# A change to a kernel

A Trainium2 kernel in raw Bass. Each change is traced through the code before it is run; then its result is given, and at the end why.

## The inputs

From the reference program:

~~~python
kernel_name = 'mk_decoder_postln_d1_seqx_r8_706f54'
~~~

The reference program's inputs, by name, type and shape:

~~~text
x: float32 [4, 512, 128]
ctx_1024: float32 [4, 77, 128]
L0_attn_W_in: float32 [642, 128]
L0_attn_conv_w: float32 [384, 1, 4]
L0_attn_conv_b: float32 [384]
L0_attn_A_log: float32 [2]
L0_attn_dt_bias: float32 [2]
L0_attn_D_skip: float32 [2]
L0_attn_W_out: float32 [128, 256]
L0_xattn_Wq: float32 [128, 128]
L0_xattn_bq: float32 [128]
L0_xattn_Wk: float32 [128, 128]
L0_xattn_bk: float32 [128]
L0_xattn_Wv: float32 [128, 128]
L0_xattn_bv: float32 [128]
L0_xattn_Wo: float32 [128, 128]
L0_xattn_bo: float32 [128]
L0_ffn_router_w: float32 [8, 128]
L0_ffn_w1: float32 [8, 256, 128]
L0_ffn_v1: float32 [8, 256, 128]
L0_ffn_w2: float32 [8, 256, 128]
~~~

## The kernel

This version passes the check below. Parts that the changes do not touch are left out, as marked.

~~~python
from contextlib import ExitStack
import numpy as np
import concourse.bass as bass
from concourse import mybir
F32 = mybir.dt.float32
F32R = mybir.dt.float32r
U32 = mybir.dt.uint32
ALU = mybir.AluOpType
ACT = mybir.ActivationFunctionType
AX = mybir.AxisListType
P = 128
NB, L, D = 4, 512, 128
NT = L // P
NS = 64
NC = 3
TAPS = 4
NH = 2
HA, DH, G, J = 16, 8, 4, 4
S = 77
E, FC = 8, 2
U = E * FC
EPS = 1e-5
UNDERFLOW = -110.0
LOG_TERMS = 8
SCALE = float(DH) ** -0.5
CW, CB, ALOG, DTB, DSK, BQ, BK, BV = 0, 12, 15, 17, 19, 21, 25, 29
NSMALL = 30
IDENT, TRI, LAST, ONES, MQ, MK, KEEP, IND, SELC, IOTA = 0, 128, 256, 384, 512, 513, 514, 515, 531, 539
NCST = 547
WZ, WX, WDT = 0, 256, 640
# ... lines 31 to 48 left out
def decoder_kernel(nc, x_feat, x_tok, ctx_feat, small, cst, bo_row, w_in, w_out, wq, wk, wv, wo,
                   router, w1, v1, w2, out):
    with ExitStack() as ctx:
        def sb(name, shape, dt=F32):
            return ctx.enter_context(nc.sbuf_tensor(name, shape, dt))
        def sem(name):
            return ctx.enter_context(nc.semaphore(name))
        xfH = sb("xfH", [P, NB * L], F32R)
        xfL = sb("xfL", [P, NB * L], F32R)
        sm = sb("sm", [P, NSMALL])
        con = sb("con", [P, NCST])
        bo = sb("bo", [P, D])
        winH = sb("winH", [P, 640], F32R)
        winL = sb("winL", [P, 640], F32R)
# ... lines 63 to 71 left out
        ident = con[:, IDENT:IDENT + P]
# ... lines 73 to 76 left out
        sel = sb("sel", [P, HA + E], F32R)
# ... lines 78 to 84 left out
        kst = sb("kst", [P, HA, S], F32R)
# ... lines 86 to 88 left out
        raw = sb("raw", [P, NC, TAPS - 1 + L])
        acc = sb("acc", [P, NC, L])
        xs = sb("xs", [P, NC, L])
        gz = sb("gz", [P, NH, L])
# ... lines 93 to 95 left out
        res = [sb(f"res{k}", [P, NT, D]) for k in range(3)]
        bst = sb("bst", [P, 3, NT, 6])
        mv = sb("mv", [P, 3, NT, 2])
        rstd = sb("rstd", [P, 3, 2, NT])
# ... lines 100 to 102 left out
        qst = sb("qst", [P, G, L], F32R)
# ... lines 104 to 106 left out
        mt = sb("mt", [P, L], F32R)
        pr = sb("pr", [P, 2, J, L])
        rsum = sb("rsum", [P, L])
        att = sb("att", [P, L])
        x2 = sb("x2", [P, NB, NT, D])
        x2H = sb("x2H", [P, L], F32R)
        x2L = sb("x2L", [P, L], F32R)
        lg = sb("lg", [P, 6, NT, E])
# ... lines 115 to 117 left out
        topf = sb("topf", [P, NT, 8])
        stage = sb("stage", [P, 8, L])
        mt_u, mt_h, ye = stage[:, 0:2, :], stage[:, 2:5, :], stage[:, 5:7, :]
        xf = x2[:, :, :, :].rearrange("p b t d -> p (b t d)")
        win = gz[:, :, :].rearrange("p h l -> p (h l)")[:, 0:642]
        wqk = dd
        wkH, wkL, cxH, cxL = qst[:, 0, :], qst[:, 1, :], qst[:, 2, 0:NB * S], qst[:, 3, 0:NB * S]
# ... lines 125 to 137 left out
        F = [ctx.enter_context(nc.psum_tensor(f"front{i}", [P, 512], F32)) for i in range(4)]
        M = [ctx.enter_context(nc.psum_tensor(f"moe{i}", [P, 512], F32)) for i in range(3)]
        Y = ctx.enter_context(nc.psum_tensor("moe_y", [P, 512], F32))
        ld_x, ld_tok, ld_late, ld_ctx, ld_w, ld_c, ld_moe = (sem(n) for n in (
            "ld_x", "ld_tok", "ld_late", "ld_ctx", "ld_w", "ld_c", "ld_moe"))
        c_low, stored = sem("c_low"), sem("stored")
# ... lines 144 to 146 left out
            "keyS", "key_in", "val_p", "val_in", "zero", "sel", "moeH", "moeL", "half")}
        counts = dict(
            proj=5, csb=2, xtT=2, btT=1, gdot=1, upd=2, ydot=2, wout_d=1, x1T=1, qdot=4, tsc=16,
            mT=1, ksc=8, pv=4, wo_d=1, x2T=1, logit=1, ab=2 * U, w2d=U,
            raw_c=3, tap0=3, tanh_c=3, tanh_z=2, ecs_r=2, dec=2, xtok_r=2, x1h=1, q32_r=4, mt_r=1,
            prob=8, attb_r=1, x2h=1, x2c_r=1, lexp=1, tanh_m=U, ye_r=E,
            conv=9, xs_r=3, gz_r=2, dd_r=8, bw_r=6, gm_r=1, m_r=8, s_r=6, y1_r=2,
            res0=1, res1=1, stat0=4, stat1=4, stat2=4, mv0=4, mv1=4, mv2=4,
            norm0=4, norm1=4, norm2=4, x1l=1, qh_r=4, qst_r=4, tmax=16, msplit=3,
# ... lines 156 to 159 left out
        done = {n: sem(n) for n in counts}
        def reach(eng, name, b, k, alone=False):
            if k <= 0:
                return
            v = counts[name] * b + k
            if not isinstance(v, int):
                if alone:
                    v = eng.to_reg(v)
                    eng.wait_ge(ld_c, 32)
                eng.wait_ge(done[name], v)
            elif v > 0:
                eng.wait_ge(done[name], v)
        def row(b):
            return bass.ds(b * L, L)
        block = ctx.enter_context(nc.Block())
        LAST_TAP = (2, 0, 1)
        AT_CONV, AT_SCAN, AT_GATE, AT_NORM1, AT_QUERY, AT_MAX, AT_SCORE, AT_SUM, AT_NORM2 = (
            range(0, 4), range(4, 6), range(6, 7), range(7, 9), range(9, 10), range(10, 12),
            range(12, 13), range(13, 15), range(15, 16))
        @block.sync
        def _(sp):
            sp.dma_start(win, w_in).then_inc(ld_w, 16)
            sp.dma_start(con[:, :], cst).then_inc(ld_c, 16)
            sp.dma_start(sm[:, :], small).then_inc(ld_c, 16)
            sp.dma_start(xf, x_feat).then_inc(ld_x, 16)
            sp.dma_start(cx, ctx_feat).then_inc(ld_ctx, 16)
            sp.dma_start(wqk[:, 1, :], wk).then_inc(ld_ctx, 16)
            sp.dma_start(wqk[:, 0, :], wq).then_inc(ld_ctx, 16)
            sp.dma_start(wvs[:, :], wv).then_inc(ld_ctx, 16)
            sp.dma_start(wout[:, :, :], w_out).then_inc(ld_late, 16)
            sp.dma_start(bo[:, :], bo_row).then_inc(ld_late, 16)
            sp.dma_start(wos[:, :], wo).then_inc(ld_late, 16)
            sp.dma_start(wr[:, :], router).then_inc(ld_late, 16)
            sp.dma_start(w1s[:, 0, :], w1).then_inc(ld_moe, 16)
            sp.dma_start(w1s[:, 1, :], v1).then_inc(ld_moe, 16)
            sp.dma_start(w2s[:, :, :], w2).then_inc(ld_moe, 16)
            def load_tokens(b):
                reach(sp, "res0", b - 1, 1)
                sp.dma_start(xt[:, :, :], x_tok[:, b, :, :]).then_inc(ld_tok, 16)
            def lower_c(b):
                reach(sp, "csd_r", b - 1, 2)
                reach(sp, "gdot", b - 1, 1)
                reach(sp, "xs_r", b, 1)
                sp.dma_start(clow[:, :], xs[NS:P, 2, :]).then_inc(c_low, 16)
            def store(b):
                reach(sp, "norm2", b, 4)
                sp.dma_start(out[:, b, :, :], x2[:, b, :, :]).then_inc(stored, 16)
            load_tokens(0)
            lower_c(0)
            with sp.Fori(1, NB) as b:
                load_tokens(b)
                lower_c(b)
                store(b - 1)
            store(NB - 1)
            sp.wait_ge(stored, 16 * NB)
        @block.tensor
        def _(pe):
            def split3(o, wH, wL, xH, xL, signal):
                pe.matmul(o, wH, xH, start=True, stop=False)
                pe.matmul(o, wH, xL, start=False, stop=False)
                pe.matmul(o, wL, xH, start=False, stop=True).then_inc(signal, 1)
            def setup():
                pe.wait_ge(ld_x, 16)
                pe.wait_ge(ld_w, 16)
                for t in range(NB * NT):
                    mm = pe.matmul(F[0][:, NH * t:NH * t + NH], xf[:, t * P:(t + 1) * P],
                                   win[:, WDT:WDT + NH], start=True, stop=True)
                mm.then_inc(su["dt_p"], 1)
                pe.wait_ge(ld_c, 32)
                pe.wait_ge(su["dta"], 2)
                pe.matmul(F[1][:, 0:NB * NT * NH], tri, dta[:, :], start=True, stop=True).then_inc(su["cs_p"], 1)
                pe.wait_ge(su["cs"], 1)
                pe.matmul(F[2][:, 0:NB * NT * NH].rearrange("p (b c) -> p b c", b=NB), last,
                          sc[:, :, 0, :], start=True, stop=True).then_inc(su["end_p"], 1)
                pe.wait_ge(su["high"], 6)
                pe.wait_ge(su["low"], 6)
                pe.wait_ge(su["end_d"], 1)
                pe.wait_ge(su["total"], 1)
                for g in range(G):
                    split3(F[g][:, 0:NB * S], wkH[:, g * P:(g + 1) * P], wkL[:, g * P:(g + 1) * P],
                           cxH, cxL, su["key_p"])
                for b in range(NB):
                    mm = pe.matmul(M[0][0:S, b * D:(b + 1) * D], cx[:, b * S:(b + 1) * S], wvs[:, :],
                                   start=True, stop=True)
                mm.then_inc(su["val_p"], 1)
            def unit(m, u):
                e, f = divmod(u, FC)
                for which in range(2):
                    k = 2 * u + which
                    if k >= 3:
                        reach(pe, "moe_u" if (k - 3) % 2 == 0 else "moe_h", m, (k - 3) // 2 + 1)
                    w = slice(u * P, (u + 1) * P)
                    split3(M[k % 3][:, :], w1H[:, which, w], w1L[:, which, w], x2H[:, :], x2L[:, :], done["ab"])
                if u >= 2:
                    down(m, u - 2)
# ... lines 255 to 264 left out
            def logits(b):
                reach(pe, "x2c_r", b, 1)
                for t in range(NT):
                    mm = pe.matmul(Y[:, t * E:(t + 1) * E], x2c[:, t * P:(t + 1) * P], wr[:, :],
                                   start=True, stop=True)
                mm.then_inc(done["logit"], 1)
                reach(pe, "x2h", b, 1)
                reach(pe, "x2l", b, 1)
            def experts_end(m):
                down(m, U - 2)
                down(m, U - 1)
            def units(m, which):
                if m is not None:
                    for u in which:
                        unit(m, u)
            def front(b, m):
                if m is not None:
                    logits(m)
                for i, col in enumerate((WX, WX + P, WX + 2 * P, WZ, WZ + P)):
                    if i == 4:
                        reach(pe, "tap0", b, 1)
                    split3(F[i % 4][:, :], winH[:, col:col + P], winL[:, col:col + P],
                           xfH[:, row(b)], xfL[:, row(b)], done["proj"])
                reach(pe, "scb_r", b, 1)
                for h in range(NH):
                    reach(pe, "tap0", b, 2 + h)
                    for c in range(NT):
                        col = scb[:, 0, NH * c + h:NH * c + h + 1]
                        mm = pe.matmul(F[1 + h][:, c * P:(c + 1) * P], col.to_broadcast([P, P]), ident,
# ... lines 294 to 296 left out
                for h in range(NH):
                    reach(pe, "xs_r", b, h + 2)
                    reach(pe, "gz_r", b, h + 1)
                    for c in range(NT):
                        mm = pe.transpose(F[(3, 0)[h]][:, c * P:(c + 1) * P], xs[:, h, c * P:(c + 1) * P], ident)
                    mm.then_inc(done["xtT"], 1)
                reach(pe, "dd_r", b, 4, alone=True)
                reach(pe, "ecs_r", b, 1, alone=True)
# ... lines 305 to 352 left out
                reach(pe, "copies", b, 4)
                for i in range(NT * G):
                    t, g = divmod(i, G)
                    if i == NT * G // 2:
                        units(m, AT_MAX[0:1])
                    if t == 0:
                        reach(pe, "qst_r", b, g + 1)
                    else:
                        reach(pe, "tmax", b, i - 3)
                    pe.matmul(F[g][:, 0:J * S], qst[:, g, t * P:(t + 1) * P],
                              kst[:, J * g:J * g + J, :].rearrange("p j s -> p (j s)"),
                              start=True, stop=True).then_inc(done["tsc"], 1)
                units(m, AT_MAX[1:])
                reach(pe, "msplit", b, 3)
                for t in range(NT):
                    mm = pe.transpose(F[0][0:2 * HA, t * P:(t + 1) * P],
                                      smHL[:, t, :, :].rearrange("p k h -> p (k h)"), ident)
                mm.then_inc(done["mT"], 1)
                reach(pe, "mt_r", b, 1)
                def scores(p):
                    reach(pe, "prob", b, p)
                    for i in range(2):
                        h = 2 * p + i
                        pe.matmul(F[i][0:S, :], kst[:, h, :], qst[:, h // J, :], start=True, stop=False)
                        mm = pe.matmul(F[i][0:S, :], sel[:, h:h + 1].to_broadcast([P, S]), mt[:, :], start=False, stop=True)
                    mm.then_inc(done["ksc"], 1)
                def values(g):
                    reach(pe, "prob", b, 2 * g + 2)
                    if g == 0:
                        reach(pe, "copies", b, 8)
                    for o, w in ((F[2], lambda h: vst[:, h, :]), (F[3], lambda h: ones[:, 32 * g:32 * g + 32])):
                        for j in range(J):
                            mm = pe.matmul(o[32 * j:32 * j + 32, :], w(J * g + j), pr[:, g % 2, j, :],
                                           start=(g == 0), stop=(g == G - 1))
                    mm.then_inc(done["pv"], 1)
                scores(0)
                for p in range(1, 8):
                    if p == 4:
                        units(m, AT_SCORE)
                    scores(p)
                    if p % 2 == 0:
                        values(p // 2 - 1)
                values(G - 1)
                units(m, AT_SUM)
                reach(pe, "attb_r", b, 1)
                for t in range(NT):
                    mm = pe.matmul(F[0][:, t * D:(t + 1) * D], att[:, t * P:(t + 1) * P], wos[:, :],
                                   start=True, stop=True)
                mm.then_inc(done["wo_d"], 1)
                units(m, AT_NORM2)
                if m is not None:
                    experts_end(m)
                reach(pe, "norm1", b, 4)
                for t in range(NT):
                    mm = pe.transpose(F[1][:, t * P:(t + 1) * P], res[1][:, t, :], ident)
                mm.then_inc(done["x2T"], 1)
            setup()
            pe.wait_ge(su["key32"], G)
            pe.wait_ge(ld_late, 64)
            pe.wait_ge(su["zero"], 5)
            pe.wait_ge(su["sel"], 1)
            front(0, None)
            pe.wait_ge(su["val_in"], 1)
            pe.wait_ge(su["moeH"], 2)
            pe.wait_ge(su["moeL"], 2)
            pe.wait_ge(ld_moe, 48)
            with pe.Fori(1, NB) as b:
                front(b, b - 1)
            logits(NB - 1)
            for u in range(U):
                unit(NB - 1, u)
            experts_end(NB - 1)
        @block.scalar
        def _(act):
# ... lines 427 to 456 left out
            def expert_out(m, e):
                reach(act, "w2d", m, FC * e + FC)
                reach(act, "yadd", m, e - 1)
                if e == 0:
                    reach(act, "lgv", m, 10)
                for t in range(NT):
                    i = act.mul(ye[:, e % 2, t * D:(t + 1) * D], Y[:, t * D:(t + 1) * D], lg[:, 5, t, e:e + 1])
                i.then_inc(done["ye_r"], 1)
            def unit(m, u):
                if u >= 4 and u % 2 == 0:
                    expert_out(m, u // 2 - 2)
                reach(act, "ab", m, 2 * u + 1)
                reach(act, "moe_h", m, u - 1)
                act.activation(mt_u[:, u % 2, :], M[2 * u % 3][:, :], ACT.Tanh).then_inc(done["tanh_m"], 1)
            def units(m, which):
                if m is not None:
                    for u in which:
                        unit(m, u)
            def experts_end(m):
                expert_out(m, E - 2)
                expert_out(m, E - 1)
            def router(m):
                reach(act, "lgv", m, 2)
                act.activation(lg[:, 1, :, :], lg[:, 0, :, :], ACT.Exp).then_inc(done["lexp"], 1)
            def front(b, m):
                for i in range(NC):
                    reach(act, "proj", b, i + 1)
                    reach(act, "conv", b - 1, 9)
                    act.activation(raw[:, i, TAPS - 1:], F[i][:, :], ACT.Copy).then_inc(done["raw_c"], 1)
                    reach(act, "xs_r", b - 1, 3)
                    act.activation(acc[:, i, :], F[i][:, :], ACT.Identity,
                                   bias=cwh[:, NC * TAPS + i:NC * TAPS + i + 1],
                                   scale=cwh[:, TAPS * i + 3:TAPS * i + 4]).then_inc(done["tap0"], 1)
                for h in range(NH):
                    reach(act, "proj", b, 4 + h)
                    reach(act, "gz_r", b - 1, 2)
                    act.activation(gz[:, h, :], F[(3, 0)[h]][:, :], ACT.Tanh).then_inc(done["tanh_z"], 1)
                for h in range(NH):
                    reach(act, "csb", b, h + 1)
                    reach(act, "csd_r", b - 1, 2)
                    act.activation(ecs[:, h, :], F[1 + h][0:NS, :], ACT.Exp).then_inc(done["ecs_r"], 1)
                units(m, AT_CONV[0:1])
                if m is not None:
                    router(m)
                for k, i in enumerate(LAST_TAP):
                    reach(act, "conv", b, 7 + k)
                    act.activation(xs[:, i, :], acc[:, i, :], ACT.Tanh).then_inc(done["tanh_c"], 1)
                units(m, AT_CONV[1:2])
                for h in range(NH):
                    reach(act, "dd_r", b, 4 * h + 4)
                    act.activation(dd[:, h, :], dd[:, h, :], ACT.Exp).then_inc(done["dec"], 1)
                units(m, AT_CONV[2:])
                for h in range(NH):
                    reach(act, "xtT", b, h + 1)
                    act.copy(raw[:, h, TAPS - 1:], F[(3, 0)[h]][:, :]).then_inc(done["xtok_r"], 1)
                units(m, AT_SCAN)
                units(m, AT_GATE)
                units(m, AT_NORM1)
                reach(act, "x1T", b, 1)
                act.activation(x1H[:, :], F[3][:, :], ACT.Copy).then_inc(done["x1h"], 1)
                for g in range(G):
                    reach(act, "qdot", b, g + 1)
# ... lines 519 to 522 left out
                units(m, AT_MAX)
                reach(act, "mT", b, 1)
                act.activation(mt[0:2 * HA, :], F[0][0:2 * HA, :], ACT.Copy).then_inc(done["mt_r"], 1)
                for p in range(8):
                    if p == 4:
                        units(m, AT_SCORE)
                    reach(act, "ksc", b, p + 1)
                    g, j = divmod(2 * p, J)
                    if g >= 2:
                        reach(act, "pv", b, g - 1)
                    for i in range(2):
                        a = act.activation(pr[0:S, g % 2, j + i, :], F[i][0:S, :], ACT.Exp, scale=SCALE)
                    a.then_inc(done["prob"], 1)
                units(m, AT_SUM)
                reach(act, "att_r", b, 1)
                act.activation(att[:, :], att[:, :], ACT.Identity, bias=sm[:, BV:BV + 1]).then_inc(done["attb_r"], 1)
                units(m, AT_NORM2)
                if m is not None:
                    experts_end(m)
                reach(act, "x2T", b, 1)
                act.copy(x2c[:, :], F[1][:, :]).then_inc(done["x2c_r"], 1)
                act.activation(x2H[:, :], F[1][:, :], ACT.Copy).then_inc(done["x2h"], 1)
            setup()
            setup_experts()
            front(0, None)
            with act.Fori(1, NB) as b:
                front(b, b - 1)
            router(NB - 1)
            for u in range(U):
                unit(NB - 1, u)
            experts_end(NB - 1)
        @block.vector
        def _(dve):
            def f32(ap):
                return ap.bitcast(F32)
# ... lines 558 to 630 left out
            def unit(m, u):
                a, k = M[2 * u % 3], M[(2 * u + 1) % 3]
                reach(dve, "tanh_m", m, u + 1)
                dve.scalar_tensor_tensor(mt_u[:, u % 2, :], mt_u[:, u % 2, :], 1.0, a[:, :],
                                         ALU.add, ALU.mult).then_inc(done["moe_u"], 1)
                reach(dve, "moe_u", m, u + 1)
                reach(dve, "ab", m, 2 * u + 2)
                reach(dve, "w2d", m, u - 2)
                dve.tensor_tensor(mt_h[:, u % 3, :], mt_u[:, u % 2, :], k[:, :], ALU.mult).then_inc(done["moe_h"], 1)
            def units(m, which):
                if m is not None:
                    for u in which:
                        unit(m, u)
            def statistics(k, b):
                if k == 2:
                    reach(dve, "yadd", b, E)
                else:
                    reach(dve, f"res{k}", b, 1)
                for t in range(NT):
                    dve.bn_stats(bst[:, k, t, :], res[k][:, t, :]).then_inc(done[f"stat{k}"], 1)
                for t in range(NT):
                    reach(dve, f"stat{k}", b, t + 1, alone=True)
                    dve.bn_aggr(mv[:, k, t, :], bst[:, k, t, :]).then_inc(done[f"mv{k}"], 1)
            def normalise(k, b, out):
                reach(dve, f"mv{k}", b, NT)
                reach(dve, f"rstd{k}", b, 1)
                for t in range(NT):
                    dve.tensor_scalar(out[:, t, :], res[k][:, t, :], mv[:, k, t, 0:1], rstd[:, k, 1, t:t + 1],
                                      ALU.subtract, ALU.mult).then_inc(done[f"norm{k}"], 1)
            def experts_end(m):
                statistics(2, m)
                normalise(2, m, x2[:, m, :, :])
            def front(b, m):
                if m is not None:
                    router_logits(m)
                for s, k in enumerate((2, 1, 0)):
                    if s == 2:
                        units(m, AT_CONV[0:1])
                    for i in range(NC) if s < 2 else LAST_TAP:
                        if s == 0:
                            reach(dve, "tap0", b, i + 1)
                        else:
                            reach(dve, "conv", b, NC * (s - 1) + i + 1)
                        dve.scalar_tensor_tensor(acc[:, i, :], raw[:, i, k:k + L], cwh[:, TAPS * i + k:TAPS * i + k + 1],
                                                 acc[:, i, :], ALU.mult, ALU.add).then_inc(done["conv"], 1)
                for h in range(NH):
                    reach(dve, "tanh_z", b, h + 1)
                    dve.scalar_tensor_tensor(gz[:, h, :], gz[:, h, :], 1.0, F[(3, 0)[h]][:, :],
                                             ALU.add, ALU.mult).then_inc(done["gz_r"], 1)
                units(m, AT_CONV[1:2])
                reach(dve, "scb_r", b, 1)
                for h in range(NH):
                    reach(dve, "csb", b, h + 1)
                    reach(dve, "ecs_r", b, h + 1)
                    for c in range(NT):
                        dve.tensor_scalar(dd[:, h, c * P:(c + 1) * P], F[1 + h][:, c * P:(c + 1) * P],
                                          scb[:, 0, NH * c + h:NH * c + h + 1], 0.0,
                                          ALU.subtract, ALU.min).then_inc(done["dd_r"], 1)
                if not isinstance(b, int):
                    dve.wait_ge(c_low, 16 * b)
                for k, i in enumerate(LAST_TAP):
                    reach(dve, "tanh_c", b, k + 1)
                    dve.scalar_tensor_tensor(xs[:, i, :], xs[:, i, :], 1.0, acc[:, i, :],
                                             ALU.add, ALU.mult).then_inc(done["xs_r"], 1)
                units(m, AT_CONV[2:3])
                if m is not None:
                    router(m)
                units(m, AT_CONV[3:])
                reach(dve, "btT", b, 1)
                for h in range(NH):
                    for c in range(NT - 1):
                        dve.tensor_scalar(bw[:, h, c, :], F[1][:, c * NS:(c + 1) * NS],
                                          scb[:, 2, NH * c + h:NH * c + h + 1], None, ALU.mult).then_inc(done["bw_r"], 1)
                reach(dve, "gdot", b, 1)
                dve.tensor_tensor(gm[:, :].rearrange("p (c q) -> p c q", c=NT),
# ... lines 706 to 747 left out
                units(m, AT_QUERY)
                for i in range(NT * G):
                    t, g = divmod(i, G)
                    if i == 3 * NT * G // 4:
                        units(m, AT_MAX[0:1])
                    reach(dve, "tsc", b, i + 1)
                    dve.tensor_reduce(smax[:, t, J * g:J * g + J], F[g][:, 0:J * S].rearrange("p (j s) -> p j s", j=J),
                                      AX.X, ALU.max).then_inc(done["tmax"], 1)
                reach(dve, "tmax", b, NT * G)
                dve.tensor_copy(smH[:, :, :], smax[:, :, :]).then_inc(done["msplit"], 1)
                reach(dve, "msplit", b, 1)
                dve.tensor_copy(smHL[:, :, 0, :], f32(smH[:, :, :])).then_inc(done["msplit"], 1)
                dve.tensor_tensor(smHL[:, :, 1, :], smax[:, :, :], f32(smH[:, :, :]), ALU.subtract).then_inc(done["msplit"], 1)
                units(m, AT_MAX[1:])
                units(m, AT_SCORE)
                reach(dve, "pv", b, G)
                dve.reciprocal(rsum[:, :], F[3][:, :]).then_inc(done["rs_r"], 1)
                units(m, AT_SUM)
                reach(dve, "rs_r", b, 1)
                dve.tensor_tensor(att[:, :], F[2][:, :], rsum[:, :], ALU.mult).then_inc(done["att_r"], 1)
                reach(dve, "wo_d", b, 1)
                reach(dve, "bo_r", b, 1)
                if m is not None:
                    reach(dve, "yadd", m, 1)
                dve.tensor_tensor(res[1][:, :, :], F[0][:, :].rearrange("p (t d) -> p t d", t=NT),
                                  x1bo[:, :, :], ALU.add).then_inc(done["res1"], 1)
                statistics(1, b)
                units(m, AT_NORM2)
                normalise(1, b, res[1])
                reach(dve, "x2h", b, 1)
                dve.tensor_tensor(x2L[:, :], F[1][:, :], f32(x2H[:, :]), ALU.subtract).then_inc(done["x2l"], 1)
                if m is not None:
                    experts_end(m)
            def per_expert(ap):
                return ap.unsqueeze(2).broadcast_to([P, NT, E])
            def router_logits(b):
                logits = Y[:, 0:NT * E].rearrange("p (t e) -> p t e", t=NT)
                reach(dve, "logit", b, 1)
                dve.tensor_reduce(lmx[:, 0, :], logits, AX.X, ALU.max).then_inc(done["lgv"], 1)
                reach(dve, "lgv", b, 1)
                dve.tensor_tensor(lg[:, 0, :, :], logits, per_expert(lmx[:, 0, :]), ALU.subtract).then_inc(done["lgv"], 1)
# ... lines 789 to 818 left out
            front(0, None)
            with dve.Fori(1, NB) as b:
                front(b, b - 1)
            router_logits(NB - 1)
            router(NB - 1)
            for u in range(U):
                unit(NB - 1, u)
            experts_end(NB - 1)
        @block.gpsimd
        def _(pool):
            def setup():
                pool.memset(half[:, :], -0.5).then_inc(su["half"], 1)
                pool.memset(raw[:, :, 0:TAPS - 1], 0.0).then_inc(su["zero"], 1)
                pool.memset(kst[:, :, :].bitcast(F32), 0.0).then_inc(su["zero"], 1)
                pool.memset(vst[:, :, :], 0.0).then_inc(su["zero"], 1)
                pool.memset(mt[:, :].bitcast(F32), 0.0).then_inc(su["zero"], 1)
                pool.wait_ge(su["zero"], 4)
                pool.memset(pr[64:P, :, :, :], 0.0).then_inc(su["zero"], 1)
                pool.wait_ge(su["zero"], 5)
                pool.wait_ge(ld_c, 32)
                pool.tensor_copy(sel[:, :], con[:, IND:IND + HA + E]).then_inc(su["sel"], 1)
            def setup_experts():
# ... lines 841 to 844 left out
                pool.wait_ge(su["moeH"], 2)
                pool.tensor_tensor(w1L[:, 1, :], w1s[:, 1, :], w1H[:, 1, :].bitcast(F32), ALU.subtract).then_inc(su["moeL"], 1)
            def expert_add(m, e):
                reach(pool, "yadd", m, e)
                reach(pool, "ye_r", m, e + 1)
                pool.tensor_tensor(res[2][:, :, :], ye[:, e % 2, :].rearrange("p (t d) -> p t d", t=NT),
                                   res[1 if e == 0 else 2][:, :, :], ALU.add).then_inc(done["yadd"], 1)
            def unit(m, u):
                if u >= 4 and u % 2 == 0:
                    expert_add(m, u // 2 - 2)
            def experts_end(m):
                expert_add(m, E - 2)
                expert_add(m, E - 1)
                deviation(2, m)
            def units(m, which):
                if m is not None:
                    for u in which:
                        unit(m, u)
            def deviation(k, b):
                reach(pool, f"mv{k}", b, NT, alone=True)
                pool.tensor_scalar(rstd[:, k, 0, :], mv[:, k, :, 1], EPS, None, ALU.add).then_inc(done[f"eps{k}"], 1)
                reach(pool, f"eps{k}", b, 1)
                pool.tensor_tensor(rstd[:, k, 1, :], rstd[:, k, 0, :], half[:, :], ALU.pow).then_inc(done[f"rstd{k}"], 1)
            def front(b, m):
                reach(pool, "wo_d", b - 1, 1)
                pool.tensor_copy(scb[:, :, :], sc[:, b, :, :]).then_inc(done["scb_r"], 1)
                if isinstance(b, int):
                    pool.wait_ge(su["key_in"], G)
# ... lines 873 to 898 left out
                units(m, AT_QUERY)
                units(m, AT_MAX)
                units(m, AT_SCORE)
                units(m, AT_SUM)
                deviation(1, b)
                units(m, AT_NORM2)
                if m is not None:
                    experts_end(m)
            setup()
            pool.wait_ge(su["end_w"], 1)
            pool.wait_ge(su["total"], 1)
            pool.wait_ge(ld_late, 64)
            setup_experts()
            front(0, None)
            with pool.Fori(1, NB) as b:
                front(b, b - 1)
            for u in range(U):
                unit(NB - 1, u)
            experts_end(NB - 1)
def kernel(**inputs):
# ... lines 919 to 955 left out
    args = {k: nc.dram_tensor(k, v.shape, mybir.dt.from_np(v.dtype), kind="ExternalInput").ap()
            for k, v in arrays.items()}
    out = nc.dram_tensor("out", (P, NB, NT, D), F32, kind="ExternalOutput").ap()
# ... lines 959 to 962 left out
~~~

## The check

Each version is built for the chip and then run in the instruction-level simulator with its race detector on. The run must end, and the outputs must be finite and agree with the reference within bounds. A version can fail by a data race, a semaphore race, a deadlock, NaN or inf, wrong values, a read of memory that it has not written, or a refusal by the build. The simulator fills memory that was never written with NaN and refuses most reads of bytes that still belong to an earlier tile. The race detector takes semaphore waits and drains, with what follows from them, as order. Queue order serves between TensorE's matmuls and transposes, except in the row-tile case below; on another engine it does not order a compute instruction's write after an earlier compute instruction's read, whatever the distance. It also counts as data races, when nothing orders them, two engines on one PSUM bank and 32-partition quadrant, reads included; two matmuls from different row tiles of one tiling mode into one bank and quadrant; and two Pool instructions in which different Q7 cores both read or both write the same 16 partitions, the cores being counted from each operand's start partition. A wait on an engine's compute instruction covers its earlier compute instructions. Most reads of SBUF or PSUM bytes last written under another tensor's name are refused, padding included.

## Change 1, to the kernel above

~~~diff
--- before.py
+++ after.py
@@ -53,6 +53,7 @@
             return ctx.enter_context(nc.sbuf_tensor(name, shape, dt))
         def sem(name):
             return ctx.enter_context(nc.semaphore(name))
+        xf = sb("xf", [P, NB * L])
         xfH = sb("xfH", [P, NB * L], F32R)
         xfL = sb("xfL", [P, NB * L], F32R)
         sm = sb("sm", [P, NSMALL])
@@ -108,7 +109,6 @@
         pr = sb("pr", [P, 2, J, L])
         rsum = sb("rsum", [P, L])
         att = sb("att", [P, L])
-        x2 = sb("x2", [P, NB, NT, D])
         x2H = sb("x2H", [P, L], F32R)
         x2L = sb("x2L", [P, L], F32R)
         lg = sb("lg", [P, 6, NT, E])
@@ -118,7 +118,6 @@
         topf = sb("topf", [P, NT, 8])
         stage = sb("stage", [P, 8, L])
         mt_u, mt_h, ye = stage[:, 0:2, :], stage[:, 2:5, :], stage[:, 5:7, :]
-        xf = x2[:, :, :, :].rearrange("p b t d -> p (b t d)")
         win = gz[:, :, :].rearrange("p h l -> p (h l)")[:, 0:642]
         wqk = dd
         wkH, wkL, cxH, cxL = qst[:, 0, :], qst[:, 1, :], qst[:, 2, 0:NB * S], qst[:, 3, 0:NB * S]
@@ -147,9 +146,9 @@
             "keyS", "key_in", "val_p", "val_in", "zero", "sel", "moeH", "moeL", "half")}
         counts = dict(
             proj=5, csb=2, xtT=2, btT=1, gdot=1, upd=2, ydot=2, wout_d=1, x1T=1, qdot=4, tsc=16,
-            mT=1, ksc=8, pv=4, wo_d=1, x2T=1, logit=1, ab=2 * U, w2d=U,
+            mT=1, ksc=HA, pv=4, wo_d=1, x2T=1, logit=1, ab=2 * U, w2d=U,
             raw_c=3, tap0=3, tanh_c=3, tanh_z=2, ecs_r=2, dec=2, xtok_r=2, x1h=1, q32_r=4, mt_r=1,
-            prob=8, attb_r=1, x2h=1, x2c_r=1, lexp=1, tanh_m=U, ye_r=E,
+            prob=HA, attb_r=1, x2h=1, x2c_r=1, lexp=1, tanh_m=U, ye_r=E,
             conv=9, xs_r=3, gz_r=2, dd_r=8, bw_r=6, gm_r=1, m_r=8, s_r=6, y1_r=2,
             res0=1, res1=1, stat0=4, stat1=4, stat2=4, mv0=4, mv1=4, mv2=4,
             norm0=4, norm1=4, norm2=4, x1l=1, qh_r=4, qst_r=4, tmax=16, msplit=3,
@@ -173,15 +172,16 @@
             return bass.ds(b * L, L)
         block = ctx.enter_context(nc.Block())
         LAST_TAP = (2, 0, 1)
-        AT_CONV, AT_SCAN, AT_GATE, AT_NORM1, AT_QUERY, AT_MAX, AT_SCORE, AT_SUM, AT_NORM2 = (
-            range(0, 4), range(4, 6), range(6, 7), range(7, 9), range(9, 10), range(10, 12),
-            range(12, 13), range(13, 15), range(15, 16))
+        AT_CONV, AT_SCAN, AT_GATE, AT_NORM1, AT_QUERY, AT_MAX, AT_SCORE = (
+            range(0, 3), range(3, 5), range(5, 6), range(6, 8), range(8, 9), range(9, 11), range(11, 16))
+        def at_score(g):
+            return AT_SCORE[g:g + 1] if g < G - 1 else AT_SCORE[g:]
         @block.sync
         def _(sp):
             sp.dma_start(win, w_in).then_inc(ld_w, 16)
             sp.dma_start(con[:, :], cst).then_inc(ld_c, 16)
             sp.dma_start(sm[:, :], small).then_inc(ld_c, 16)
-            sp.dma_start(xf, x_feat).then_inc(ld_x, 16)
+            sp.dma_start(xf[:, :], x_feat).then_inc(ld_x, 16)
             sp.dma_start(cx, ctx_feat).then_inc(ld_ctx, 16)
             sp.dma_start(wqk[:, 1, :], wk).then_inc(ld_ctx, 16)
             sp.dma_start(wqk[:, 0, :], wq).then_inc(ld_ctx, 16)
@@ -203,13 +203,16 @@
                 sp.dma_start(clow[:, :], xs[NS:P, 2, :]).then_inc(c_low, 16)
             def store(b):
                 reach(sp, "norm2", b, 4)
-                sp.dma_start(out[:, b, :, :], x2[:, b, :, :]).then_inc(stored, 16)
+                sp.dma_start(out[:, b, :, :], res[2][:, :, :]).then_inc(stored, 16)
             load_tokens(0)
             lower_c(0)
             with sp.Fori(1, NB) as b:
                 load_tokens(b)
                 lower_c(b)
                 store(b - 1)
+                total = sp.to_reg(16 * b)
+                sp.wait_ge(ld_c, 32)
+                sp.wait_ge(stored, total)
             store(NB - 1)
             sp.wait_ge(stored, 16 * NB)
         @block.tensor
@@ -277,17 +280,23 @@
                 if m is not None:
                     for u in which:
                         unit(m, u)
+            def router(m):
+                reach(pe, "norm1", m, 4)
+                for t in range(NT):
+                    mm = pe.transpose(F[0][:, t * P:(t + 1) * P], res[1][:, t, :], ident)
+                mm.then_inc(done["x2T"], 1)
+                logits(m)
             def front(b, m):
-                if m is not None:
-                    logits(m)
                 for i, col in enumerate((WX, WX + P, WX + 2 * P, WZ, WZ + P)):
+                    if i == 3 and m is not None:
+                        router(m)
                     if i == 4:
-                        reach(pe, "tap0", b, 1)
-                    split3(F[i % 4][:, :], winH[:, col:col + P], winL[:, col:col + P],
+                        reach(pe, "tap0", b, 3)
+                    split3(F[(1, 2, 3, 0, 3)[i]][:, :], winH[:, col:col + P], winL[:, col:col + P],
                            xfH[:, row(b)], xfL[:, row(b)], done["proj"])
                 reach(pe, "scb_r", b, 1)
                 for h in range(NH):
-                    reach(pe, "tap0", b, 2 + h)
+                    reach(pe, "tap0", b, 1 + h)
                     for c in range(NT):
                         col = scb[:, 0, NH * c + h:NH * c + h + 1]
                         mm = pe.matmul(F[1 + h][:, c * P:(c + 1) * P], col.to_broadcast([P, P]), ident,
@@ -298,7 +307,7 @@
                     reach(pe, "xs_r", b, h + 2)
                     reach(pe, "gz_r", b, h + 1)
                     for c in range(NT):
-                        mm = pe.transpose(F[(3, 0)[h]][:, c * P:(c + 1) * P], xs[:, h, c * P:(c + 1) * P], ident)
+                        mm = pe.transpose(F[(0, 3)[h]][:, c * P:(c + 1) * P], xs[:, h, c * P:(c + 1) * P], ident)
                     mm.then_inc(done["xtT"], 1)
                 reach(pe, "dd_r", b, 4, alone=True)
                 reach(pe, "ecs_r", b, 1, alone=True)
@@ -354,7 +363,7 @@
                 for i in range(NT * G):
                     t, g = divmod(i, G)
                     if i == NT * G // 2:
-                        units(m, AT_MAX[0:1])
+                        units(m, AT_MAX)
                     if t == 0:
                         reach(pe, "qst_r", b, g + 1)
                     else:
@@ -362,22 +371,20 @@
                     pe.matmul(F[g][:, 0:J * S], qst[:, g, t * P:(t + 1) * P],
                               kst[:, J * g:J * g + J, :].rearrange("p j s -> p (j s)"),
                               start=True, stop=True).then_inc(done["tsc"], 1)
-                units(m, AT_MAX[1:])
                 reach(pe, "msplit", b, 3)
                 for t in range(NT):
                     mm = pe.transpose(F[0][0:2 * HA, t * P:(t + 1) * P],
                                       smHL[:, t, :, :].rearrange("p k h -> p (k h)"), ident)
                 mm.then_inc(done["mT"], 1)
                 reach(pe, "mt_r", b, 1)
-                def scores(p):
-                    reach(pe, "prob", b, p)
-                    for i in range(2):
-                        h = 2 * p + i
-                        pe.matmul(F[i][0:S, :], kst[:, h, :], qst[:, h // J, :], start=True, stop=False)
-                        mm = pe.matmul(F[i][0:S, :], sel[:, h:h + 1].to_broadcast([P, S]), mt[:, :], start=False, stop=True)
-                    mm.then_inc(done["ksc"], 1)
+                def scores(h):
+                    i = h % 2
+                    reach(pe, "prob", b, h - 1)
+                    pe.matmul(F[i][0:S, :], kst[:, h, :], qst[:, h // J, :], start=True, stop=False)
+                    pe.matmul(F[i][0:S, :], sel[:, h:h + 1].to_broadcast([P, S]), mt[:, :],
+                              start=False, stop=True).then_inc(done["ksc"], 1)
                 def values(g):
-                    reach(pe, "prob", b, 2 * g + 2)
+                    reach(pe, "prob", b, J * g + J)
                     if g == 0:
                         reach(pe, "copies", b, 8)
                     for o, w in ((F[2], lambda h: vst[:, h, :]), (F[3], lambda h: ones[:, 32 * g:32 * g + 32])):
@@ -385,27 +392,21 @@
                             mm = pe.matmul(o[32 * j:32 * j + 32, :], w(J * g + j), pr[:, g % 2, j, :],
                                            start=(g == 0), stop=(g == G - 1))
                     mm.then_inc(done["pv"], 1)
-                scores(0)
-                for p in range(1, 8):
-                    if p == 4:
-                        units(m, AT_SCORE)
-                    scores(p)
-                    if p % 2 == 0:
-                        values(p // 2 - 1)
+                for h in range(HA):
+                    scores(h)
+                    g, j = divmod(h, J)
+                    if j == 1:
+                        units(m, at_score(g))
+                        if g:
+                            values(g - 1)
                 values(G - 1)
-                units(m, AT_SUM)
+                if m is not None:
+                    experts_end(m)
                 reach(pe, "attb_r", b, 1)
                 for t in range(NT):
                     mm = pe.matmul(F[0][:, t * D:(t + 1) * D], att[:, t * P:(t + 1) * P], wos[:, :],
                                    start=True, stop=True)
                 mm.then_inc(done["wo_d"], 1)
-                units(m, AT_NORM2)
-                if m is not None:
-                    experts_end(m)
-                reach(pe, "norm1", b, 4)
-                for t in range(NT):
-                    mm = pe.transpose(F[1][:, t * P:(t + 1) * P], res[1][:, t, :], ident)
-                mm.then_inc(done["x2T"], 1)
             setup()
             pe.wait_ge(su["key32"], G)
             pe.wait_ge(ld_late, 64)
@@ -418,7 +419,7 @@
             pe.wait_ge(ld_moe, 48)
             with pe.Fori(1, NB) as b:
                 front(b, b - 1)
-            logits(NB - 1)
+            router(NB - 1)
             for u in range(U):
                 unit(NB - 1, u)
             experts_end(NB - 1)
@@ -475,6 +476,10 @@
             def experts_end(m):
                 expert_out(m, E - 2)
                 expert_out(m, E - 1)
+            def columns(m):
+                reach(act, "x2T", m, 1)
+                act.activation(x2H[:, :], F[0][:, :], ACT.Copy).then_inc(done["x2h"], 1)
+                act.copy(x2c[:, :], F[0][:, :]).then_inc(done["x2c_r"], 1)
             def router(m):
                 reach(act, "lgv", m, 2)
                 act.activation(lg[:, 1, :, :], lg[:, 0, :, :], ACT.Exp).then_inc(done["lexp"], 1)
@@ -482,15 +487,17 @@
                 for i in range(NC):
                     reach(act, "proj", b, i + 1)
                     reach(act, "conv", b - 1, 9)
-                    act.activation(raw[:, i, TAPS - 1:], F[i][:, :], ACT.Copy).then_inc(done["raw_c"], 1)
+                    act.activation(raw[:, i, TAPS - 1:], F[1 + i][:, :], ACT.Copy).then_inc(done["raw_c"], 1)
                     reach(act, "xs_r", b - 1, 3)
-                    act.activation(acc[:, i, :], F[i][:, :], ACT.Identity,
+                    act.activation(acc[:, i, :], F[1 + i][:, :], ACT.Identity,
                                    bias=cwh[:, NC * TAPS + i:NC * TAPS + i + 1],
                                    scale=cwh[:, TAPS * i + 3:TAPS * i + 4]).then_inc(done["tap0"], 1)
+                if m is not None:
+                    columns(m)
                 for h in range(NH):
                     reach(act, "proj", b, 4 + h)
                     reach(act, "gz_r", b - 1, 2)
-                    act.activation(gz[:, h, :], F[(3, 0)[h]][:, :], ACT.Tanh).then_inc(done["tanh_z"], 1)
+                    act.activation(gz[:, h, :], F[(0, 3)[h]][:, :], ACT.Tanh).then_inc(done["tanh_z"], 1)
                 for h in range(NH):
                     reach(act, "csb", b, h + 1)
                     reach(act, "csd_r", b - 1, 2)
@@ -501,14 +508,13 @@
                 for k, i in enumerate(LAST_TAP):
                     reach(act, "conv", b, 7 + k)
                     act.activation(xs[:, i, :], acc[:, i, :], ACT.Tanh).then_inc(done["tanh_c"], 1)
-                units(m, AT_CONV[1:2])
+                units(m, AT_CONV[1:])
                 for h in range(NH):
                     reach(act, "dd_r", b, 4 * h + 4)
                     act.activation(dd[:, h, :], dd[:, h, :], ACT.Exp).then_inc(done["dec"], 1)
-                units(m, AT_CONV[2:])
                 for h in range(NH):
                     reach(act, "xtT", b, h + 1)
-                    act.copy(raw[:, h, TAPS - 1:], F[(3, 0)[h]][:, :]).then_inc(done["xtok_r"], 1)
+                    act.copy(raw[:, h, TAPS - 1:], F[(0, 3)[h]][:, :]).then_inc(done["xtok_r"], 1)
                 units(m, AT_SCAN)
                 units(m, AT_GATE)
                 units(m, AT_NORM1)
@@ -523,30 +529,24 @@
                 units(m, AT_MAX)
                 reach(act, "mT", b, 1)
                 act.activation(mt[0:2 * HA, :], F[0][0:2 * HA, :], ACT.Copy).then_inc(done["mt_r"], 1)
-                for p in range(8):
-                    if p == 4:
-                        units(m, AT_SCORE)
-                    reach(act, "ksc", b, p + 1)
-                    g, j = divmod(2 * p, J)
-                    if g >= 2:
+                for h in range(HA):
+                    g, j = divmod(h, J)
+                    reach(act, "ksc", b, h + 1)
+                    if g >= 2 and j == 0:
                         reach(act, "pv", b, g - 1)
-                    for i in range(2):
-                        a = act.activation(pr[0:S, g % 2, j + i, :], F[i][0:S, :], ACT.Exp, scale=SCALE)
-                    a.then_inc(done["prob"], 1)
-                units(m, AT_SUM)
+                    act.activation(pr[0:S, g % 2, j, :], F[h % 2][0:S, :], ACT.Exp, scale=SCALE).then_inc(done["prob"], 1)
+                    if j == 1:
+                        units(m, at_score(g))
+                if m is not None:
+                    experts_end(m)
                 reach(act, "att_r", b, 1)
                 act.activation(att[:, :], att[:, :], ACT.Identity, bias=sm[:, BV:BV + 1]).then_inc(done["attb_r"], 1)
-                units(m, AT_NORM2)
-                if m is not None:
-                    experts_end(m)
-                reach(act, "x2T", b, 1)
-                act.copy(x2c[:, :], F[1][:, :]).then_inc(done["x2c_r"], 1)
-                act.activation(x2H[:, :], F[1][:, :], ACT.Copy).then_inc(done["x2h"], 1)
             setup()
             setup_experts()
             front(0, None)
             with act.Fori(1, NB) as b:
                 front(b, b - 1)
+            columns(NB - 1)
             router(NB - 1)
             for u in range(U):
                 unit(NB - 1, u)
@@ -657,15 +657,15 @@
                 for t in range(NT):
                     dve.tensor_scalar(out[:, t, :], res[k][:, t, :], mv[:, k, t, 0:1], rstd[:, k, 1, t:t + 1],
                                       ALU.subtract, ALU.mult).then_inc(done[f"norm{k}"], 1)
-            def experts_end(m):
-                statistics(2, m)
-                normalise(2, m, x2[:, m, :, :])
             def front(b, m):
                 if m is not None:
-                    router_logits(m)
+                    add_attention(m)
                 for s, k in enumerate((2, 1, 0)):
-                    if s == 2:
-                        units(m, AT_CONV[0:1])
+                    if s == 1 and m is not None:
+                        normalise(1, m, res[1])
+                    if s == 2 and m is not None:
+                        low_columns(m)
+                        router_logits(m)
                     for i in range(NC) if s < 2 else LAST_TAP:
                         if s == 0:
                             reach(dve, "tap0", b, i + 1)
@@ -675,9 +675,9 @@
                                                  acc[:, i, :], ALU.mult, ALU.add).then_inc(done["conv"], 1)
                 for h in range(NH):
                     reach(dve, "tanh_z", b, h + 1)
-                    dve.scalar_tensor_tensor(gz[:, h, :], gz[:, h, :], 1.0, F[(3, 0)[h]][:, :],
+                    dve.scalar_tensor_tensor(gz[:, h, :], gz[:, h, :], 1.0, F[(0, 3)[h]][:, :],
                                              ALU.add, ALU.mult).then_inc(done["gz_r"], 1)
-                units(m, AT_CONV[1:2])
+                units(m, AT_CONV[0:1])
                 reach(dve, "scb_r", b, 1)
                 for h in range(NH):
                     reach(dve, "csb", b, h + 1)
@@ -688,14 +688,14 @@
                                           ALU.subtract, ALU.min).then_inc(done["dd_r"], 1)
                 if not isinstance(b, int):
                     dve.wait_ge(c_low, 16 * b)
+                units(m, AT_CONV[1:2])
                 for k, i in enumerate(LAST_TAP):
                     reach(dve, "tanh_c", b, k + 1)
                     dve.scalar_tensor_tensor(xs[:, i, :], xs[:, i, :], 1.0, acc[:, i, :],
                                              ALU.add, ALU.mult).then_inc(done["xs_r"], 1)
-                units(m, AT_CONV[2:3])
                 if m is not None:
                     router(m)
-                units(m, AT_CONV[3:])
+                units(m, AT_CONV[2:])
                 reach(dve, "btT", b, 1)
                 for h in range(NH):
                     for c in range(NT - 1):
@@ -748,8 +748,8 @@
                 units(m, AT_QUERY)
                 for i in range(NT * G):
                     t, g = divmod(i, G)
-                    if i == 3 * NT * G // 4:
-                        units(m, AT_MAX[0:1])
+                    if i == NT * G // 2 + G:
+                        units(m, AT_MAX)
                     reach(dve, "tsc", b, i + 1)
                     dve.tensor_reduce(smax[:, t, J * g:J * g + J], F[g][:, 0:J * S].rearrange("p (j s) -> p j s", j=J),
                                       AX.X, ALU.max).then_inc(done["tmax"], 1)
@@ -758,26 +758,23 @@
                 reach(dve, "msplit", b, 1)
                 dve.tensor_copy(smHL[:, :, 0, :], f32(smH[:, :, :])).then_inc(done["msplit"], 1)
                 dve.tensor_tensor(smHL[:, :, 1, :], smax[:, :, :], f32(smH[:, :, :]), ALU.subtract).then_inc(done["msplit"], 1)
-                units(m, AT_MAX[1:])
                 units(m, AT_SCORE)
                 reach(dve, "pv", b, G)
                 dve.reciprocal(rsum[:, :], F[3][:, :]).then_inc(done["rs_r"], 1)
-                units(m, AT_SUM)
                 reach(dve, "rs_r", b, 1)
                 dve.tensor_tensor(att[:, :], F[2][:, :], rsum[:, :], ALU.mult).then_inc(done["att_r"], 1)
+                if m is not None:
+                    statistics(2, m)
+            def add_attention(b):
                 reach(dve, "wo_d", b, 1)
                 reach(dve, "bo_r", b, 1)
-                if m is not None:
-                    reach(dve, "yadd", m, 1)
                 dve.tensor_tensor(res[1][:, :, :], F[0][:, :].rearrange("p (t d) -> p t d", t=NT),
                                   x1bo[:, :, :], ALU.add).then_inc(done["res1"], 1)
                 statistics(1, b)
-                units(m, AT_NORM2)
-                normalise(1, b, res[1])
+            def low_columns(b):
                 reach(dve, "x2h", b, 1)
-                dve.tensor_tensor(x2L[:, :], F[1][:, :], f32(x2H[:, :]), ALU.subtract).then_inc(done["x2l"], 1)
-                if m is not None:
-                    experts_end(m)
+                reach(dve, "x2c_r", b, 1)
+                dve.tensor_tensor(x2L[:, :], F[0][:, :], f32(x2H[:, :]), ALU.subtract).then_inc(done["x2l"], 1)
             def per_expert(ap):
                 return ap.unsqueeze(2).broadcast_to([P, NT, E])
             def router_logits(b):
@@ -819,11 +816,14 @@
             front(0, None)
             with dve.Fori(1, NB) as b:
                 front(b, b - 1)
+            add_attention(NB - 1)
+            normalise(1, NB - 1, res[1])
+            low_columns(NB - 1)
             router_logits(NB - 1)
             router(NB - 1)
             for u in range(U):
                 unit(NB - 1, u)
-            experts_end(NB - 1)
+            statistics(2, NB - 1)
         @block.gpsimd
         def _(pool):
             def setup():
@@ -847,6 +847,10 @@
             def expert_add(m, e):
                 reach(pool, "yadd", m, e)
                 reach(pool, "ye_r", m, e + 1)
+                if e == 0 and isinstance(m, int):
+                    pool.wait_ge(stored, 16 * m)
+                elif e == 0:
+                    pool.wait_ge(ld_tok, 16 * (m + 2))
                 pool.tensor_tensor(res[2][:, :, :], ye[:, e % 2, :].rearrange("p (t d) -> p t d", t=NT),
                                    res[1 if e == 0 else 2][:, :, :], ALU.add).then_inc(done["yadd"], 1)
             def unit(m, u):
@@ -856,6 +860,10 @@
                 expert_add(m, E - 2)
                 expert_add(m, E - 1)
                 deviation(2, m)
+                reach(pool, "rstd2", m, 1, alone=True)
+                for t in range(NT):
+                    pool.tensor_scalar(res[2][:, t, :], res[2][:, t, :], mv[:, 2, t, 0:1], rstd[:, 2, 1, t:t + 1],
+                                       ALU.subtract, ALU.mult).then_inc(done["norm2"], 1)
             def units(m, which):
                 if m is not None:
                     for u in which:
@@ -866,6 +874,8 @@
                 reach(pool, f"eps{k}", b, 1)
                 pool.tensor_tensor(rstd[:, k, 1, :], rstd[:, k, 0, :], half[:, :], ALU.pow).then_inc(done[f"rstd{k}"], 1)
             def front(b, m):
+                if m is not None:
+                    deviation(1, m)
                 reach(pool, "wo_d", b - 1, 1)
                 pool.tensor_copy(scb[:, :, :], sc[:, b, :, :]).then_inc(done["scb_r"], 1)
                 if isinstance(b, int):
@@ -899,9 +909,6 @@
                 units(m, AT_QUERY)
                 units(m, AT_MAX)
                 units(m, AT_SCORE)
-                units(m, AT_SUM)
-                deviation(1, b)
-                units(m, AT_NORM2)
                 if m is not None:
                     experts_end(m)
             setup()
@@ -912,6 +919,7 @@
             front(0, None)
             with pool.Fori(1, NB) as b:
                 front(b, b - 1)
+            deviation(1, NB - 1)
             for u in range(U):
                 unit(NB - 1, u)
             experts_end(NB - 1)
~~~

### Trace

1. Hunks in order.
- `xf` becomes its own SBUF tensor `[P, NB * L]`; `x2` and the `xf` view of it go.
- `counts`: `ksc` and `prob` go from 8 to HA = 16 per trip.
- Unit ranges: CONV 0-2, SCAN 3-4, GATE 5, NORM1 6-7, QUERY 8, MAX 9-10, SCORE 11-15. `at_score(g)` is added; AT_SUM and AT_NORM2 are gone.
- SP: `store` reads `res[2]`; a wait on `stored` at 16*b through a register closes each trip.
- PE: `router(m)` moves the x2 transpose to F[0] in the next trip. Projections use banks F[1], F[2], F[3], F[0], F[3]. The csb waits drop by one, and the xtT banks become (0,3).
- PE: all of AT_MAX runs at i == 8; scores go head by head; `experts_end` comes before `attb_r`.
- ACT: `columns(m)` is added, banks are shifted, AT_CONV[1:] moves before `dec`, exps are per head.
- DVE: `add_attention`, `normalise(1)` and `low_columns` move into the next trip. All of AT_MAX runs at i == 12. norm2 leaves DVE.
- Pool: norm2 in place on `res[2]`, a wait on `ld_tok` or `stored` at e == 0, and `deviation(1, m)` first in `front`.

2. Space. `x2` was 4*4*128*4 = 8192 bytes per partition, and `xf` is 4*512*4 = 8192. There is no growth. Uses of `xf` in the unprinted parts of setup are not guessed at.

3. `res[2]` reuse. Can Pool's `expert_add(m, 0)` overwrite bytes that store(m-1) still reads? In trip b, m+2 = b+1, so Pool waits ld_tok >= 16*(b+1). That needs load_tokens(b), which SP issues only after trip b-1's `sp.wait_ge(stored, total)` with total 16*(b-1). Trip 1: ld_tok 32, no store yet. Trip 2: 48, after stored 16. Trip 3: 64, after stored 32. The tail has m = 3 and waits stored 48, which is three stores. The Trainium skill's DMA page says that only the full increment shows that data has landed, and full multiples are used here.

4. norm2 on Pool. `deviation(2, m)` waits mv2 at 4 of m, which covers the bn_stats reads of `res[2]`; then `reach(pool, "rstd2", m, 1, alone=True)` covers the scale. All operands are in SBUF, with two F32 pointer scalars. Is the next write of rstd[:, 2, 1] ordered after these reads? norm2 leads to SP's store, to `stored`, to the next token load, to Pool's ld_tok wait. DVE's next write of bst/mv k=2 follows yadd of the next m, which Pool issues after that chain. Both are ordered.

5. `add_attention` lost `reach(dve, "yadd", m, 1)`. Does res[1] get overwritten while expert 0 reads it? `statistics(2, m)` at the end of the trip waits yadd at E = 8 and precedes the next `add_attention` on DVE. PE's reads of res[1] are covered by x2h, which follows x2T. This access is safe.

6. Trip start, banks. PE writes F[1..3] after `attb_r` of the previous trip. That wait covers ACT's exps and, through att_r, DVE's reads of F[2] and F[3]. F[0] holds wo_d, read by `add_attention`; PE's `router` waits norm1 at 4 before writing it. Projection 3 into F[0] follows `logits`, which waits x2c_r, x2h and x2l, all three readers. Projection 4 into F[3] waits tap0 at 3, the reader of F[3]. csb on F[1], F[2] waits tap0 at 1, 2, again the right readers. DVE reads F[0] in `low_columns` only after both ACT copies, so the engines do not share the bank.

7. Does the trip start block? PE's projections 0-2 need no later work. ACT makes tap0 1-3, then `columns` waits x2T. DVE runs the first taps, then normalises once Pool's `deviation(1, m)` has answered mv1; PE transposes, ACT copies, DVE subtracts. No cycle. What follows xtT on PE (lines 305 to 352) is left out, including any wait tied to the swapped banks.

8. Early units. DVE does unit 0 after gz and unit 1 before xs_r. ACT does 0, router, tanh_c, then 1 and 2. PE's unit 2 needs moe_h 1 and moe_u 2, from DVE units 0 and 1. ACT unit 2 needs ab 5, whose k = 4 needs moe_h 1. DVE's unit 1 needs tanh_m 2, and ACT reaches it after conv 9, which is already issued. PE's placing of AT_CONV is not printed; nothing here shows a block.

9. AT_MAX, trip b = 1, m = 0. PE has `if i == NT * G // 2: units(m, AT_MAX)`, that is, i == 8, before matmul 8. Eight tsc increments of this trip exist at that point. The units are 9 and 10. Before each product with k >= 3 PE does `reach(pe, "moe_u" if (k - 3) % 2 == 0 else "moe_h", m, (k - 3) // 2 + 1)`.
- u = 9: k = 18 gives moe_h 8, unit 7. k = 19 gives moe_u 9, unit 8 in AT_QUERY. DVE does both before its score loop.
- u = 10: k = 20 gives moe_h 9, unit 8. k = 21 gives moe_u 10, which is DVE's first increment of unit 9.

10. Where is DVE's unit 9? `if i == NT * G // 2 + G: units(m, AT_MAX)`, that is, i == 12. Before that DVE runs i = 8 with `reach(dve, "tsc", b, i + 1)`, which is tsc 9 of the trip. PE issues the ninth tsc matmul only after `units(m, AT_MAX)` returns. So PE waits for moe_u 10, DVE for tsc 9, and each lies behind the other in its queue.

11. Is there another source for either count? moe_u is incremented only in DVE's `unit`, once per unit; units 0 to 8 give 9. tsc is incremented only in PE's loop. Could leftovers from another trip serve? In trip 1 m is 0, so the moe_u target is exactly 10, and tsc is 16 + 9 = 25 against 24 reached. Neither is met. `down` inside PE's unit does not add such increments to either loop.

12. Was the split meaningful before? PE ran only unit 10 at i == 8, and its k = 21 needed moe_u 10, unit 9, then in AT_QUERY and thus done before DVE's loop. Unit 11 came after PE's loop. With the range shifted to 9-10 and both at i == 8, the second unit depends on the first one's DVE half, which sits four tiles later. This confirms step 10.

13. Scores. Head h waits prob h-1, covering the previous use of F[h % 2]; `values(g)` waits prob 4g+4. ACT waits pv at g-1 when it starts pr slot g % 2 anew at g = 2, 3. PE's at_score gives 11, 12, 13, then 14 and 15. This part is sound but is not reached with m = 0.

14. Weighing. The reuse of res[2] and res[1] and the new bank order close on printed waits. The cycle of step 10 arises in the first looped trip on every schedule: PE stuck before product 21 on moe_u 10, DVE stuck on tsc 25. No printed access before it is unordered. The forecast is a deadlock.

Verdict before the run: it deadlocks (chance of passing: 3 in 100).

### Result

The version deadlocked.

~~~text
DeadlockException: Deadlock detected!
simulate(): machine quiescent with 14 timeline(s) still parked — deadlock:
  Core 0: DVE waits for PE, PE waits for DVE.
  The program has branches, so an instruction said to be still to come may never run.
  Core 0: DVE is stuck at I-2508 (TensorReduce, kernel.py:754): tsc (Sem149) is 24 and must be >= 25. PE I-727 (Matmult, kernel.py:371) adds 1 on each pass of its loop, and PE is stuck in that loop at I-778; 15 more instructions would add to it.
  Core 0: PE is stuck at I-778 (Matmult, kernel.py:221): moe_u (Sem205) is 9 and must be >= 10. DVE I-2189 (TensorScalarPtr, kernel.py:634) adds 1 on each pass of its loop, and DVE is stuck in that loop at I-2508; 31 more instructions would add to it.
  Core 0: ACT is stuck at I-1591 (Activation, kernel.py:531): mT (Sem150) is 1 and must be >= 2. PE I-825 (Mat
~~~

## Trying a fix

Step 10 found it: PE's stuck `moe_u` 9 against 10 is product 21 of unit 10, and DVE's `tsc` 24 against 25 is matmul 8, behind that unit. Unit 10 must follow the matmuls DVE needs, so it moves to i == 12; unit 9 stays.

~~~diff
--- before.py
+++ after.py
@@ -364,5 +364,7 @@
                     t, g = divmod(i, G)
                     if i == NT * G // 2:
-                        units(m, AT_MAX)
+                        units(m, AT_MAX[0:1])
+                    if i == NT * G // 2 + G:
+                        units(m, AT_MAX[1:])
                     if t == 0:
                         reach(pe, "qst_r", b, g + 1)
~~~

Unit 9 at i == 8 needs only units 7 and 8. Matmuls 8 to 11 then bring DVE to i == 12, where its unit 9 gives `moe_u` 10 for PE's unit 10. The paired units 14 and 15 need no later score from DVE, so they should not block. No count or space changes. The main risk is a hidden race after this point, or in left-out lines that use the swapped banks. Chance of passing: 80 in 100.

The patched version passed the check.

The pass confirms the cycle and clears the rest of the change for this check; the patched version was not run on a chip. The patch cures the fault without adding a wait. It gives up only PE's grouping of units 9 and 10 at one point. Another place to mend, not run, is DVE: its `units(m, AT_MAX)` at i == 8 needs eight score tiles, which PE has issued by then.

## Why change 1 failed

The deciding rule, from the code: a wait can end only if its producer does not stand, in its own queue, behind a wait that needs this one to end first. Before the change, PE's score loop held only a unit whose counts DVE raised before its own loop. A chip would hang too (not run): the Trainium skill's page on debugging hangs names unsatisfiable semaphore waits as a cause.

The trace in hindsight. Step 10 decided it, fed by the waits worked out in step 9 and closed by the totals of step 11. Step 12 rightly names the old protection. The pass of the patched version settles, for the check, the reuse of `res[2]` and `res[1]`, the new bank order, the early units and the scores, which steps 3 to 8 and 13 took up. Steps 7 and 8 had left open the hidden PE lines, with the placing of AT_CONV, and step 11 spoke of the hidden `down` without its text.

To carry over. When interleaved work units are renumbered or grouped at one point inside a loop shared by two in-order engines, compute for each unit the count it waits for, and check that the partner engine issues that increment before any wait of its own that needs an increment queued behind this point.
